# A change to a kernel

A Trainium2 kernel in raw Bass. Each change is traced through the code before it is run; then its result is given, and at the end why.

## The inputs

From the reference program:

~~~python
kernel_name = 'mk_gps_d2_gnn_r8_d6e15e'
~~~

The reference program's inputs, by name, type and shape:

~~~text
x: float32 [6250, 256]
src: int32 [200000]
dst: int32 [200000]
edge_type_8: int32 [200000]
L0_gnn_W: float32 [8, 256, 256]
L0_gnn_W_root: float32 [256, 256]
L0_gnn_bias: float32 [256]
L0_mix_Wqkv: float32 [256, 768]
L0_mix_Wproj: float32 [256, 256]
L0_mix_bproj: float32 [256]
L0_mix_ln_g: float32 [256]
L0_mix_ln_b: float32 [256]
L0_mix_Wg1: float32 [256, 64]
L0_mix_bg1: float32 [64]
L0_mix_Wg2: float32 [64, 256]
L0_mix_bg2: float32 [256]
L0_ffn_W_fx: float32 [256, 512]
L0_ffn_b_fx: float32 [512]
L0_ffn_W_x: float32 [256, 512]
L0_ffn_b_x: float32 [512]
L0_ffn_W_slice: float32 [64, 64]
L0_ffn_b_slice: float32 [64]
L0_ffn_W_q: float32 [64, 64]
L0_ffn_W_k: float32 [64, 64]
L0_ffn_W_v: float32 [64, 64]
L0_ffn_W_out: float32 [512, 256]
L0_ffn_b_out: float32 [256]
L0_ffn_temperature: float32 [1, 8, 1, 1]
L1_gnn_w_neigh: float32 [256, 256]
L1_gnn_w_self: float32 [256, 256]
L1_gnn_b_self: float32 [256]
L1_mix_Wqkv: float32 [1536, 256]
L1_mix_Wout: float32 [256, 512]
L1_mix_bout: float32 [256]
L1_ffn_router_w: float32 [8, 256]
L1_ffn_w1: float32 [8, 256, 256]
L1_ffn_b1: float32 [8, 256]
L1_ffn_w2: float32 [8, 256, 256]
L1_ffn_b2: float32 [8, 256]
~~~

## The kernel

This version passes the check below. Parts that the changes do not touch are left out, as marked.

~~~python
import concourse.bass as bass
from concourse import mybir
from contextlib import ExitStack
FP32 = mybir.dt.float32
BF16 = mybir.dt.bfloat16
I32 = mybir.dt.int32
U16 = mybir.dt.uint16
ALU = mybir.AluOpType
ACT = mybir.ActivationFunctionType
AX = mybir.AxisListType.X
P = 128
N = 6250
C = 256
KC = C // P
NT = -(-N // P)
# ... lines 16 to 18 left out
R = 8
ET = -(-E // P)
GRP = 4
G = -(-ET // GRP)
T = G * GRP
BPB = 4
NPR = -(-(G + NT - 1) // BPB) * BPB
NB = NPR // BPB
CPT = -(-NPR // NT)
# ... lines 28 to 32 left out
SEL = P // GRP + NT - 1
# ... lines 34 to 49 left out
SPB = 6
# ... lines 51 to 53 left out
def build(nc, x, src, dst, etype, gnn0_w, gnn0_root, gnn0_bias, mix_wqkv, mix_wq_t, mix_wproj, mix_bproj,
# ... lines 55 to 59 left out
    with ctx:
        sems = {}
        share = {}
        ended = {}
        def take_turns(lane, step, count):
# ... lines 65 to 73 stand in the diff
                "kv_k_mm kv_v_mm kv_sqk kv_sqv kv_v kv_ss kv_v1 kv_pv kv_root kv_inv kv_n1 kv_n2 kv_n3 kv_krs kv_kn "
                "kv_dots_mm kq_mm kq_add",
                "c_x3 c_st c_ag c_var c_rstd c_xn c_x4_t c_x4t c_x34 c_r c_r_mm"):
            for n_, step_ in enumerate(steps.split()):
                take_turns(f"tile_step_{n_}", step_, NT)
# ... lines 79 to 95 left out
        for lane, steps in (
                ("sum_mm", [("g0_sum_mm", NPR), ("g1_sum_mm", NPR)]),
                ("add", [("g0_add", NPR), ("g1_add", NPR)]),
                ("oh", [("g0_oh", NPR + 3), ("g1_oh", NPR + 2)]),
# ... lines 100 to 106 left out
                ("once_3", [("fs_tok_mm", 1), ("d_f_mm", KC)]),
                ("once_4", [("fs_tok", 4), ("w_comb", KC)]),
                ("once_5", [("fs_tokt_mm", 1), ("b_comb", 1)])):
# ... lines 110 to 120 stand in the diff
            for h in range(RS):
                take_turns(f"rows{h}", f"{step_}_rows{h}", 16 * GRP * len(range(h, G, RS)))
        def sem(name):
            name = share.get(name, (name, 0))[0]
            if name not in sems:
                sems[name] = ctx.enter_context(nc.semaphore(name))
            return sems[name]
# ... lines 128 to 133 left out
        y_table = dram("y_table", (NP * R, C))
        y_rows = y_table.rearrange("(n r) c -> n (r c)", r=R)
# ... lines 136 to 145 left out
        typ_t = sb("typ_t", [P, (NPR + 4) * GRP])
        win = sb("win", [1, NPR + 4], I32)
        cnt_at = sb("cnt_at", [1, NT * CPT], I32)
# ... lines 149 to 157 left out
        ident = sb("ident", [P, P])
        identb = sb("identb", [P, P], BF16)
        iota = sb("iota", [P, P])
        ones = sb("ones", [P, P])
# ... lines 162 to 173 left out
        bank = [ctx.enter_context(nc.psum_tensor(f"bank{i}", [P, 512], FP32)) for i in range(8)]
# ... lines 175 to 177 left out
            def take(self, cols, dt=FP32, parts=P):
                words_ = -(-cols // 2) if dt in (BF16, U16) else cols
                a = arena[0:parts, self.at:self.at + words_]
                self.at += words_
                assert self.at <= 30000, self.at
                return a if dt == FP32 else a.bitcast(dt)
        ar = Arena()
# ... lines 185 to 234 left out
        ar = Arena(sort_at)
        x_at = [ar.take(NPR + 4, BF16) for _ in range(TB)]
        x_sel = [ar.take(SEL * GRP).rearrange("p (n j) -> p n j", j=GRP) for _ in range(TB)]
        assert ar.at <= sort_at + 3 * ECOLS
        ar = Arena()
        w_all = ar.take(KC * R * C).rearrange("p (k n) -> p k n", k=KC)
        w_root = ar.take(KC * C).rearrange("p (k n) -> p k n", k=KC)
        w_k0 = ar.take(KC * C).rearrange("p (k n) -> p k n", k=KC)
# ... lines 243 to 246 left out
        lnb = ar.take(KC)
        lnb_b = ar.take(KC * P).rearrange("p (k n) -> p k n", k=KC)
        bg1_b = ar.take(64)
# ... lines 250 to 258 stand in the diff
        stats = [ar.take(6) for _ in range(2)]
        mv = [ar.take(2) for _ in range(2)]
        veps = [ar.take(16) for _ in range(2)]
        rstd = [ar.take(16) for _ in range(2)]
        gstats = [ar.take(6) for _ in range(2)]
        gmean = [ar.take(2) for _ in range(2)]
        xnt = [ar.take(C) for _ in range(2)]
        ysb = [ar.take(R * C) for _ in range(2)]
# ... lines 267 to 273 stand in the diff
        idx_s = ar.take(CH * GRP, I32)
        oh = [ar.take(GRP * P).rearrange("p (j n) -> p j n", j=GRP) for _ in range(4)]
        off_sq = [ar.take(GRP * P).rearrange("p (j n) -> p j n", j=GRP) for _ in range(2)]
        woh = [ar.take(GRP * P).rearrange("p (j n) -> p j n", j=GRP) for _ in range(2)]
        drow = [ar.take(GRP * P, U16) for _ in range(BPB)]
        tohb = [ar.take(GRP * R, BF16).rearrange("p (j n) -> p j n", j=GRP) for _ in range(BPB)]
        oht = [ar.take(GRP * P, BF16) for _ in range(BPB)]
        wsel = [ar.take(GRP * 3 * R).rearrange("p (j k n) -> p j k n", j=GRP, k=3) for _ in range(2)]
        wgt = [ar.take(GRP) for _ in range(2)]
        rc_rest = ar.take(NT * R).rearrange("p (w r) -> p w r", r=R)
        rc_part = ar.take(NT * R).rearrange("p (w r) -> p w r", r=R)
        ar = Arena(0)
# ... lines 286 to 291 left out
        bdc = ar.take(KC * P).rearrange("p (k n) -> p k n", k=KC)
        cden = ar.take(KC)
        assert ar.at <= KC * R * C
# ... lines 295 to 300 stand in the diff
        m_sig = ar.take(C)
        m_pr = ar.take(C)
        m_prt = ar.take(C)
# ... lines 304 to 309 left out
        assert ar.at <= after_norm0
        ar = Arena()
# ... lines 312 to 365 left out
        ar = Arena(after_a)
# ... lines 367 to 370 left out
        ar = Arena()
# ... lines 372 to 406 left out
        ar = Arena(kv_at)
# ... lines 408 to 421 left out
        ar = Arena(after_c)
# ... lines 423 to 429 left out
        ar = Arena(after_norm0)
# ... lines 431 to 439 left out
        ar = Arena(x4_at)
# ... lines 441 to 444 left out
        s_wt = [ar.take(2) for _ in range(SPB)]
        ar = Arena(after_c)
        assert ar.at <= after_norm0
        s_xt = [ar.take(C) for _ in range(3)]
# ... lines 449 to 451 left out
        def upto(step, value):
            return sem(step), value + share.get(step, (step, 0))[1]
        def due(value):
            return not isinstance(value, int) or value > 0
# ... lines 456 to 478 left out
        def is_last(t):
            return isinstance(t, int) and t == NT - 1
        def rows_of(t):
            return LAST if is_last(t) else P
# ... lines 483 to 494 left out
        def at(v, t):
            return v[:, t, :] if isinstance(t, int) else v[:, bass.ds(t, 1), :].rearrange("p a c -> p (a c)")
        def span(v, start, n):
            return v[:, start:start + n] if isinstance(start, int) else v[:, bass.ds(start, n)]
        def windows(eng, first, n, table=win, most=NT - 1):
            _, ws = nc.values_load_multi_w_load_instructions(
                span(table, first, n), engines=[eng.engine], min_val=0, max_val=most,
                skip_runtime_bounds_check_because="a target is below N, so its window is below NT")
            return list(ws)
# ... lines 504 to 698 left out
                sp.wait_ge(*upto("r_tiles", half + 1))
# ... lines 700 to 724 left out
        def _(pool):
# ... lines 726 to 758 left out
            for t, s, n in node_tiles(pool):
                pool.wait_ge(*upto("n0_var", t + 1))
                alone(pool)
                pool.tensor_tensor(rstd[s][:, 0:1], veps[s][:, 0:1], mhalf[:, 0:1], ALU.pow).then_inc(sem("n0_rstd"), 1)
                if not due(t):
                    pool.wait_ge(*upto("w0_in", 16 * 9))
                pool.tensor_copy(at(acc, t), bias0_b).then_inc(sem("n0_init"), 1)
            pool.wait_ge(*upto("n0_gvar", 1))
            pool.tensor_tensor(grstd[:, :], grstd[:, :], mhalf[:, 0:1].broadcast_to([P, NT]), ALU.pow).then_inc(sem("n0_grstd"), 1)
            pool.wait_ge(*upto("n0_grstd", 1))
            pool.wait_ge(*upto("n0_init", NT))
# ... lines 770 to 793 left out
            pool.iota(tok_i, pattern=[[P, NT]], base=0, channel_multiplier=1).then_inc(sem("zero_t"), 1)
# ... lines 795 to 797 left out
            def scatter(t):
                if t % RB == 0:
                    pool.wait_ge(*upto("r_pos", t // RB + 1))
# ... lines 801 to 834 left out
        def _(act):
            if phase_end(act):
                return
            for t, s, n in skewed(act):
                if s[0] is not None:
                    t_, s_, n_ = s
                    if due(16 * n_):
                        act.wait_ge(*upto(f"n0_y_out{s_}", 16 * n_))
                    for b_ in range(4):
                        act.wait_ge(*upto(f"n0_y_mm{b_}", t_ + 1))
                        act.activation(ysb[s_][:, 512 * b_:512 * b_ + 512], bank[b_][:, :], ACT.Copy).then_inc(sem("n0_y_act"), 1)
                if t[0] is not None:
# ... lines 847 to 853 stand in the diff
                    act.wait_ge(*upto("n0_xnt", t_ + 1))
                    alone(act)
                    act.dma_start(tile(xnt_d, t_), xnt[s_]).then_inc(sem(f"n0_xnt_out{s_}"), 16)
# ... lines 857 to 863 left out
            def load_keys(m):
                act.dma_start(m_xnt, tile(xnt_d, m)).then_inc(sem("m1_in"), 16)
            def load_queries(m, r):
                act.dma_start(m_xnt, tile(xnt_d, m)).then_inc(sem("m2_in"), 16)
# ... lines 868 to 871 left out
            for h, group in enumerate(windows(act, 0, BPB, grp, G - 1)):
                load_targets(group, h)
            for i, m1, m2 in gather_bodies(act):
                groups = windows(act, i * BPB + BPB, BPB, grp, G - 1)
                for h in range(BPB):
                    act.wait_ge(*upto("g0_oh", i * BPB + h + 1))
# ... lines 878 to 891 stand in the diff
                            act.wait_ge(*upto("m1_hg_t", m1))
                        act.activation(hg, g_b, ACT.Gelu, scale=-1.0).then_inc(sem("m1_hg"), 1)
                        act.wait_ge(*upto("m1_hg_t", m1 + 1))
                        if due(m1):
                            act.wait_ge(*upto("m1_hgt_out", 16 * m1))
                        act.activation(hgt, bank[4][0:64, C + 64:C + 64 + P], ACT.Copy).then_inc(sem("m1_hgt"), 1)
                        act.wait_ge(*upto("m1_hgt", m1 + 1))
                        alone(act)
                        act.dma_start(tile(hgt_d, m1), hgt).then_inc(sem("m1_hgt_out"), 16)
                        if is_last(m1):
                            act.wait_ge(*upto("m1_hgt_out", 16 * NT))
                            load_queries(0, P)
                    if m2 is not None and h == 0:
                        act.wait_ge(*upto("m2_g_mm", m2 + 1))
                        if due(m2):
                            act.wait_ge(*upto("m2_pr", m2))
                        act.activation(m_sig, bank[5][:, 0:C], ACT.Sigmoid).then_inc(sem("m2_sig"), 1)
                    if m2 is not None and h == 1:
                        if due(m2):
                            act.wait_ge(*upto("m2_out", m2))
                            alone(act)
                            act.dma_start(rows(xm_d, m2 - 1), m_out).then_inc(sem("m2_st"), 16)
                        if not is_last(m2):
                            act.wait_ge(*upto("m2_g_mm", m2 + 1))
                            alone(act)
                            act.wait_ge(*upto("m2_xb", m2 + 1))
                            alone(act)
                            load_queries(m2 + 1, LAST if isinstance(m2, int) and m2 == NT - 2 else P)
                    if m2 is not None and h == 2:
                        act.wait_ge(*upto("m2_prt_mm", m2 + 1))
                        if due(m2):
                            act.wait_ge(*upto("m2_f_mm", m2))
                        act.activation(m_prt, bank[2][:, 0:C], ACT.Copy).then_inc(sem("m2_prt"), 1)
            act.wait_ge(*upto("m2_out", NT))
# ... lines 926 to 929 left out
            for _, (tb, sb_, nb), (t_, s_, n_), (td, sd, nd) in deep():
                if td is not None:
# ... lines 932 to 934 left out
                    act.activation(a_swt[sd], bank[3][:, :], ACT.Copy).then_inc(sem("f1_swt"), 1)
                if tb is not None:
# ... lines 937 to 939 left out
                    act.activation(a_xnt[sb_], bank[0][:, 0:C], ACT.Copy).then_inc(sem("f1_xnt"), 1)
                if t_ is not None:
# ... lines 942 to 944 left out
                    act.activation(a_ex[s_], a_lg[s_], ACT.Exp).then_inc(sem("f1_ex"), 1)
# ... lines 946 to 956 left out
            for (t, s, n), (tb, sb_, nb), (t_, s_, n_) in stepped():
                if tb is not None:
# ... lines 959 to 962 left out
                    act.activation(a_xnt[sb_], bank[2][:, 0:C], ACT.Copy).then_inc(sem("f2_xnt"), 1)
                    act.wait_ge(*upto("f2_xnt", tb + 1))
                    act.dma_start(tile(xnt3_d, tb), a_xnt[sb_]).then_inc(sem(f"f2_xnt_out{sb_}"), 16)
                if t_ is not None:
                    act.wait_ge(*upto("f2_z_mm", t_ + 1))
                    if due(t_ - 1):
                        act.wait_ge(*upto(f"f2_z_out{s_}", 16 * n_))
                    act.activation(k_z[s_], bank[3][:, 0:C], ACT.Copy).then_inc(sem("f2_z"), 1)
# ... lines 971 to 1039 left out
            def activate(q, s, ex):
# ... lines 1041 to 1043 left out
                for f in range(KC):
                    bias = b1_c[:, bass.ds(ex, 1), f:f + 1].rearrange("p a k -> p (a k)")
# ... lines 1046 to 1060 left out
        def _(dve):
            step = [0]
            def chain(ins):
                step[0] += 1
                ins.then_inc(sem("dve_chain"), 1)
                dve.wait_ge(sem("dve_chain"), step[0])
# ... lines 1067 to 1150 left out
            for b_ in range(TB):
                n_ = min(SEL, NPR - P // GRP * b_)
                dve.scalar_tensor_tensor(x_sel[b_][:, 0:n_, :], p_grp1[:, P // GRP * b_:P // GRP * b_ + n_].unsqueeze(2).broadcast_to([P, n_, GRP]),
                                         x_grp1[:, b_:b_ + 1], x_sub.unsqueeze(1).broadcast_to([P, n_, GRP]),
                                         ALU.is_equal, ALU.mult).then_inc(sem("sel"), 1)
# ... lines 1156 to 1164 left out
            for b_ in range(TB):
                n_ = min(P, T - P * b_)
                dve.wait_ge(*upto("tables_mm", b_ + 1))
                dve.tensor_copy(idx_t[:, P * b_:P * b_ + n_], bank[b_ % 2][:, 0:n_]).then_inc(sem("tables"), 1)
            dve.wait_ge(*upto("sel_mm", 1))
            for k in range(4):
                n_ = min(P, NPR - P * k)
                dve.tensor_tensor(dl_t[:, GRP * P * k:GRP * (P * k + n_)].rearrange("p (n j) -> p n j", j=GRP),
                                  bank[k][:, 0:GRP * n_].rearrange("p (n j) -> p n j", j=GRP),
                                  p_base[:, P * k:P * k + n_].unsqueeze(2).broadcast_to([P, n_, GRP]), ALU.subtract).then_inc(sem("tables"), 1)
            dve.wait_ge(*upto("sel_mm", 2))
            for k in range(4):
                n_ = min(P, NPR - P * k)
                dve.tensor_copy(typ_t[:, GRP * P * k:GRP * (P * k + n_)], bank[4 + k][:, 0:GRP * n_]).then_inc(sem("tables"), 1)
# ... lines 1179 to 1182 left out
            for k in range(KC):
                dve.tensor_scalar(wg1[:, k, :], wg1_raw[:, k, :], lng[:, k:k + 1], None, ALU.mult).then_inc(sem("gate_w"), 1)
                dve.tensor_copy(lnb_b[:, k, :], lnb[:, k:k + 1].broadcast_to([P, P])).then_inc(sem("gate_w"), 1)
            dve.wait_ge(*upto("gate_w_mm", 2))
            chain(dve.tensor_copy(wg1_sum, bank[7][:, 0:64]))
            dve.tensor_tensor(gate_b, bank[6][:, 0:64], bg1_b, ALU.add).then_inc(sem("gate_b"), 1)
            dve.wait_ge(*upto("gate_b", 1))
# ... lines 1190 to 1198 left out
            def one_hots(v, wide, values, g):
                return dve.tensor_tensor(v, iota[:, 0:wide].unsqueeze(1).broadcast_to([P, GRP, wide]),
                                         span(values, g * GRP, GRP).unsqueeze(2).broadcast_to([P, GRP, wide]), ALU.is_equal)
            def to_count(t, ks):
                for k in ks:
                    g = t * CPT + k
# ... lines 1205 to 1216 stand in the diff
                        dve.wait_ge(*upto("n0_t", t_ - 1))
                    dve.tensor_scalar(xn[s_][:, 0:C], xin[s_], mv[s_][:, 0:1], rstd[s_][:, 0:1], ALU.subtract, ALU.mult).then_inc(sem("n0_xn"), 1)
                    to_count(t_, (2, 3))
                    dve.wait_ge(*upto("n0_xn", t_ + 1))
                    if due(t_ - 1):
                        dve.wait_ge(*upto("n0_gmv", t_ - 1))
                    dve.bn_stats(gstats[s_], xn[s_][:, 0:C]).then_inc(sem("n0_gst"), 1)
                    dve.wait_ge(*upto("n0_gst", t_ + 1))
                    alone(dve)
                    dve.bn_aggr(gmean[s_], gstats[s_]).then_inc(sem("n0_gag"), 1)
                    dve.wait_ge(*upto("n0_gag", t_ + 1))
                    dve.tensor_copy(at(gmv, t_), gmean[s_]).then_inc(sem("n0_gmv"), 1)
                if s[0] is not None:
# ... lines 1230 to 1246 stand in the diff
            chain(dve.tensor_scalar(rdeg[:, :], rdeg[:, :], 1.0, None, ALU.max))
            chain(dve.tensor_copy(degm[:, :], rdeg[:, :]))
            chain(dve.reciprocal(rdeg[:, :], rdeg[:, :]))
            chain(dve.tensor_scalar(cnt[:, :, :], cnt[:, :, :], 1.0, None, ALU.max))
            chain(dve.reciprocal(cnt[:, :, :], cnt[:, :, :]))
            rest = cnt[:, :, :]
            for k in range(3):
                part = rc3[:, :, R * k:R * k + R]
                chain(dve.tensor_copy(part, rest))
                if k < 2:
                    chain(dve.tensor_copy(rc_part, part))
                    chain(dve.tensor_tensor(rc_rest, rest, rc_part, ALU.subtract))
# ... lines 1259 to 1261 left out
            def add_sum(pre, p, w, h):
                if isinstance(p, int) and p < 0:
# ... lines 1264 to 1273 left out
            def targets(g, h):
# ... lines 1275 to 1277 left out
                dve.tensor_scalar(oht[h], drow[h], col(node_at, g), None, ALU.is_equal).then_inc(sem("g0_oh"), 1)
            def relations(g, h):
                if due(g - BPB + 1):
                    dve.wait_ge(*upto("g0_wsel", g - BPB + 1))
                one_hots(tohb[h], R, typ_t, g).then_inc(sem("g0_toh"), 1)
            def select(g, h):
                b_ = h % 2
                dve.wait_ge(*upto("g0_toh", g + 1))
# ... lines 1286 to 1288 left out
                dve.tensor_tensor(wsel[b_], tohb[h].unsqueeze(2).broadcast_to([P, GRP, 3, R]),
                                  bank[7][:, 0:GRP * 3 * R].rearrange("p (j k n) -> p j k n", j=GRP, k=3), ALU.mult).then_inc(sem("g0_wsel"), 1)
            def weights(g, h):
# ... lines 1292 to 1295 left out
                dve.tensor_reduce(wgt[b_], wsel[b_].rearrange("p j k n -> p j (k n)"), AX, ALU.add).then_inc(sem("g0_wgt"), 1)
# ... lines 1297 to 1299 left out
                for j in range(GRP):
                    dve.tensor_scalar(woh[b_][:, j, :], iota[:, :], span(dl_t, g * GRP + j, 1), wgt[b_][:, j:j + 1],
                                      ALU.is_equal, ALU.mult).then_inc(sem("g0_woh"), 1)
            for g in range(3):
                targets(g, g)
                relations(g, g)
            select(0, 0)
# ... lines 1307 to 1314 stand in the diff
                    dve.tensor_copy(m_v.rearrange("p (k n) -> p k n", k=KC)[:, :, 0:P],
                                    bank[5][:, 0:C].rearrange("p (k n) -> p k n", k=KC)).then_inc(sem("m1_v"), 1)
                    dve.wait_ge(*upto("g0_add", added))
# ... lines 1318 to 1324 stand in the diff
                        dve.wait_ge(*upto("m1_hg", m))
# ... lines 1326 to 1335 stand in the diff
                    for k in range(KC):
                        dve.tensor_copy(w_qc[:, k, :], bank[4 + k][:, 0:C]).then_inc(sem("m_qc"), 1)
            def mixer_queries(m, h):
                r = rows_of(m)
                if h == 0:
                    dve.wait_ge(*upto("m2_in", 48 * (m + 1)))
                    if due(m):
                        dve.wait_ge(*upto("m2_out", m))
                    dve.tensor_tensor(m_xb[0:r, :], m_x[0:r, :], bproj_b[0:r, :], ALU.add).then_inc(sem("m2_xb"), 1)
                if h == 1:
                    dve.wait_ge(*upto("m2_sig", m + 1))
                    if due(m):
                        dve.wait_ge(*upto("m2_prt_mm", m))
                    dve.tensor_tensor(m_pr, m_sig, bank[4][:, 0:C], ALU.mult).then_inc(sem("m2_pr"), 1)
                if h == 3:
                    dve.wait_ge(*upto("m2_f_mm", m + 1))
                    dve.wait_ge(*upto("m2_xb", m + 1))
                    if due(m):
                        dve.wait_ge(*upto("m2_st", 16 * m))
                    dve.tensor_tensor(m_out, m_xb, bank[3][:, 0:C], ALU.add).then_inc(sem("m2_out"), 1)
# ... lines 1356 to 1361 stand in the diff
                    g = i * BPB + h
                    relations(g + 3, (h + 3) % BPB)
# ... lines 1364 to 1366 left out
                    add_sum("g0", g - 1, ws[h], (h + 3) % BPB)
# ... lines 1368 to 1375 left out
            add_sum("g0", NPR - 1, windows(dve, NPR - 1, 1)[0], 3)
# ... lines 1377 to 1386 left out
            dve.tensor_copy(bx3, bx_c.unsqueeze(2).broadcast_to([P, 4, 3])).then_inc(sem("rtemp"), 1)
            chain(dve.tensor_scalar(rtemp_r, temp_c, 0.1, 5.0, ALU.max, ALU.min))
            dve.reciprocal(rtemp_r, rtemp_r).then_inc(sem("rtemp"), 1)
# ... lines 1390 to 1392 left out
            for k in range(KC):
                dve.tensor_tensor(heads(w_log[:, k, :]), heads(bank[k][:, :]), rtemp_b.unsqueeze(2).broadcast_to([P, 8, 64]), ALU.mult).then_inc(sem("w_log"), 1)
# ... lines 1395 to 1398 left out
            for (t, s, n), (tb, sb_, nb), (t_, s_, n_), _ in deep():
                if tb is not None:
# ... lines 1401 to 1404 left out
                    dve.tensor_scalar(a_xn[tb % 4][:, 0:C], acc[:, tb, :], a_mv[sb_][:, 0:1], a_rstd[sb_], ALU.subtract, ALU.mult).then_inc(sem("f1_xn"), 1)
                if t_ is not None:
# ... lines 1407 to 1410 left out
                    dve.tensor_reduce(a_max[s_], heads(lg[:, :]), AX, ALU.max).then_inc(sem("f1_mx"), 1)
# ... lines 1412 to 1414 left out
                    dve.tensor_tensor(heads(a_lg[s_]), heads(lg[:, :]), a_max[s_].unsqueeze(2).broadcast_to([P, 8, 64]), ALU.subtract).then_inc(sem("f1_lg"), 1)
# ... lines 1416 to 1421 left out
                if t_ is not None:
                    dve.wait_ge(*upto("f1_ex", t_ + 1))
                    dve.tensor_reduce(a_sum[s_], heads(a_ex[s_]), AX, ALU.add).then_inc(sem("f1_sm"), 1)
                    dve.wait_ge(*upto("f1_sm", t_ + 1))
                    dve.reciprocal(a_rsum[s_], a_sum[s_]).then_inc(sem("f1_rs"), 1)
# ... lines 1427 to 1430 left out
                    dve.tensor_tensor(heads(a_sw[s_]), heads(a_ex[s_]), a_rsum[s_].unsqueeze(2).broadcast_to([P, 8, 64]), ALU.mult).then_inc(sem("f1_sw"), 1)
# ... lines 1432 to 1554 left out
            for i, m1, m2 in gather_bodies(dve):
                ws = sum_windows(i)
# ... lines 1557 to 1621 left out
                        dve.tensor_tensor(seen[:, b_ + 1, :], seen[:, b_, :], seen_f, ALU.add).then_inc(sem("r_sel"), 1)
                    else:
                        dve.tensor_copy(seen[:, b_ + 1, :], seen_f).then_inc(sem("r_sel"), 1)
# ... lines 1625 to 1637 left out
                    dve.tensor_tensor(x4_all[:, slots, C + 3], rb[4], rb[5], ALU.mult).then_inc(sem("r_pos"), 1)
# ... lines 1639 to 1661 left out
                dve.tensor_tensor(ours(tile_row, 0), r_row, iota[0:1, 0:NSH], ALU.add).then_inc(sem("r_tiles"), 1)
# ... lines 1663 to 1703 left out
            def weigh(q, h):
                row = s_x[h % 3]
                dve.scalar_tensor_tensor(s_wt[h][:, 0:1], row[:, C + 1:C + 2], col(code, q), row[:, C + 2:C + 3], ALU.is_equal, ALU.mult).then_inc(sem("s_wt"), 1)
                dve.tensor_copy(s_tok[h], row.bitcast(I32)[:, C:C + 1]).then_inc(sem("s_wt"), 1)
                dve.wait_ge(*upto("s_wt", 3 * q + 2))
                dve.tensor_tensor(s_wt[h][:, 1:2], s_wt[h][:, 0:1], row[:, C + 3:C + 4], ALU.add).then_inc(sem("s_wt"), 1)
            dve.wait_ge(*upto("w_moe_in", 64))
            for i in expert_tiles(dve):
                ex = windows(dve, i * SPB, SPB, tile_exp, NE - 1)
                for h in range(SPB):
                    q = i * SPB + h
                    dve.wait_ge(*upto("s_t_mm", q + 1))
                    if due(q - 2):
                        dve.wait_ge(*upto("s_h_mm", q - 2))
                    dve.tensor_copy(s_xt[h % 3], bank[h % 2][:, 0:C]).then_inc(sem("s_xt"), 1)
# ... lines 1719 to 1722 left out
            dve.wait_ge(*upto("s_wt", 3 * NST))
# ... lines 1724 to 1727 left out
        def _(pe):
            mm = pe.matmul
            def transposes(dst_, src_, n_=KC):
                for k in range(n_):
                    last = pe.transpose(dst_[:, P * k:P * k + P], src_[:, P * k:P * k + P], ident[:, :])
                return last
# ... lines 1734 to 1739 left out
            with pe.If(unsorted > 0):
                pe.wait_ge(*upto("q_start", 3))
                for w in target_windows(pe):
# ... lines 1743 to 1747 left out
                    mm(bank[5][0:EROWS, 1:2], ones[0:EROWS, 0:EROWS], total, start=True, stop=True).then_inc(sem("q_offs_mm"), 1)
# ... lines 1749 to 1757 left out
            for b_ in range(TB):
                if due(b_ - 1):
                    pe.wait_ge(*upto("tables", b_ - 1))
                mm(bank[b_ % 2][:, 0:P], r_idx[:, P * b_:P * b_ + P], ident[:, :], start=True, stop=True).then_inc(sem("tables_mm"), 1)
# ... lines 1762 to 1764 left out
            for v, b0_ in ((r_dst, 0), (r_typ, 4)):
# ... lines 1766 to 1768 left out
                for b_ in range(TB):
                    p0, p1 = P // GRP * b_, min(P // GRP * b_ + SEL, NPR)
                    for k in range(p0 // P, (p1 - 1) // P + 1):
                        a_, z_ = max(p0, P * k), min(p1, P * k + P)
                        last = mm(bank[b0_ + k][:, GRP * (a_ - P * k):GRP * (z_ - P * k)], v[:, P * b_:P * b_ + P],
                                  x_sel[b_][:, a_ - p0:z_ - p0, :].rearrange("p n j -> p (n j)"), start=False, stop=False, skip_group_check=True)
# ... lines 1775 to 1778 left out
            for k in range(KC):
                last = mm(bank[7][:, 0:64], ones[:, :], wg1[:, k, :], start=k == 0, stop=k == KC - 1)
            last.then_inc(sem("gate_w_mm"), 1)
            for k in range(KC):
                last = mm(bank[6][:, 0:64], lnb_b[:, k, :], wg1_raw[:, k, :], start=k == 0, stop=k == KC - 1)
            last.then_inc(sem("gate_w_mm"), 1)
# ... lines 1785 to 1801 stand in the diff
                    t_, s_, n_ = s
                    pe.wait_ge(*upto("n0_xnt", t_ + 1))
                    for b_ in range(4):
                        if due(t_):
                            pe.wait_ge(*upto("n0_y_act", 4 * (t_ - 1) + b_ + 1))
                        for k in range(KC):
                            last = mm(bank[b_][:, :], xnt[s_][:, P * k:P * k + P], w_all[:, k, 512 * b_:512 * b_ + 512], start=k == 0, stop=k == KC - 1)
                        last.then_inc(sem(f"n0_y_mm{b_}"), 1)
                if tc is not None:
                    t_, s_, n_ = t
                    pe.wait_ge(*upto("n0_xn", t_ + 1))
# ... lines 1813 to 1833 stand in the diff
                pe.wait_ge(*upto(f"{pre}_landed", (group & 511) + 1))
                alone(pe)
                slot = group & (RS - 1)
# ... lines 1837 to 1842 left out
            def look(g, h, w):
# ... lines 1844 to 1846 left out
                for j in range(GRP):
                    last = mm(bank[7][:, 3 * R * j:3 * R * (j + 1)], oht[h][:, P * j:P * j + P], at(rc3, w), start=True, stop=True)
                last.then_inc(sem("g0_look_mm"), 1)
            ws = windows(pe, 0, 2)
            for g in range(2):
                look(g, g, ws[g])
            def mixer_keys(m, h):
# ... lines 1854 to 1864 stand in the diff
                    if due(m):
                        pe.wait_ge(*upto("m1_v", m))
                        pe.wait_ge(*upto("m1_root", m))
                    for k in range(KC):
                        mm(bank[5][:, 0:C], m_xnt[:, P * k:P * k + P], w_v0[:, k, :], start=k == 0, stop=k == KC - 1)
                    for k in range(KC):
# ... lines 1871 to 1885 stand in the diff
            def mixer_context(h):
                if h == 1:
                    pe.wait_ge(*upto("w_mix_in", 80))
                    pe.wait_ge(*upto("m_bdc", KC))
                    pe.wait_ge(*upto("m1_hgt", NT))
                    pe.wait_ge(*upto("m1_root", NT))
                    pe.wait_ge(*upto("m1_v", NT))
                    for i_ in range(KC):
                        for j in range(KC):
                            last = mm(bank[4 + i_][:, P * j:P * j + P], w_qt[:, j, P * i_:P * i_ + P], bdc[:, j, :], start=True, stop=True)
                        last.then_inc(sem("m_qc_mm"), 1)
            def mixer_queries(m, h):
                if h == 0:
# ... lines 1899 to 1901 left out
                    if due(m):
                        pe.wait_ge(*upto("m2_pr", m))
                        pe.wait_ge(*upto("m2_sig", m))
# ... lines 1905 to 1907 left out
                    mm(bank[5][:, 0:C], m_hgt, wg2, start=False, stop=True).then_inc(sem("m2_g_mm"), 1)
                if h == 2:
                    pe.wait_ge(*upto("m2_pr", m + 1))
                    if due(m):
                        pe.wait_ge(*upto("m2_prt", m))
                    transposes(bank[2], m_pr).then_inc(sem("m2_prt_mm"), 1)
                if h == 3:
                    pe.wait_ge(*upto("m2_prt", m + 1))
                    if due(m):
                        pe.wait_ge(*upto("m2_out", m))
                    for k in range(KC):
                        last = mm(bank[3][:, 0:C], m_prt[:, P * k:P * k + P], w_proj[:, k, :], start=k == 0, stop=k == KC - 1)
                    last.then_inc(sem("m2_f_mm"), 1)
            for i, m1, m2 in gather_bodies(pe):
                ws = windows(pe, i * BPB + 2, BPB)
# ... lines 1923 to 1942 left out
            mm(bank[2][:, 0:8], ones[0:1, :], rtemp_r, start=True, stop=True).then_inc(sem("wl_mm"), 1)
# ... lines 1944 to 2112 left out
                last.then_inc(sem("r_rank_mm"), 1)
# ... lines 2114 to 2129 left out
                    mm(bank[5][:, 0:8], ones_b[:, :], seen[:, HB, :], start=True, stop=True).then_inc(sem("r_count_mm"), 1)
            ranks(NBT - 1)
            pe.wait_ge(*upto("r_tiles", 1))
            mm(bank[5][:, 8:16], ones_b[:, :], seen[:, NBT, :], start=True, stop=True).then_inc(sem("r_count_mm"), 1)
            pe.wait_ge(*upto("r_tiles", 2))
# ... lines 2135 to 2141 left out
                transposes(bank[h % 2], s_x[h % 3][:, 0:C]).then_inc(sem("s_t_mm"), 1)
# ... lines 2143 to 2151 left out
                last.then_inc(sem("s_h_mm"), 1)
# ... lines 2153 to 2208 left out
~~~

## The check

Each version is built for the chip and then run in the instruction-level simulator with its race detector on. The run must end, and the outputs must be finite and agree with the reference within bounds. A version can fail by a data race, a semaphore race, a deadlock, NaN or inf, wrong values, a read of memory that it has not written, or a refusal by the build. The simulator fills memory that was never written with NaN and refuses most reads of bytes that still belong to an earlier tile.

## Change 1, to the kernel above

~~~diff
--- before.py
+++ after.py
@@ -65,9 +65,9 @@
             share[step] = (lane, ended.get(lane, 0))
             ended[lane] = ended.get(lane, 0) + count
         for steps in (
-                "n0_t n0_xnt n0_xn n0_var n0_rstd n0_init n0_gst n0_gag n0_gmv n0_st n0_ag n0_km n0_km_mm "
+                "n0_t n0_xnt n0_xn n0_var n0_rstd n0_init n0_gst n0_gag n0_gmv n0_st n0_ag "
                 "n0_y_mm0 n0_y_mm1 n0_y_mm2 n0_y_mm3",
-                "m1_k_mm m1_v_mm m1_ek m1_v m1_ctx_mm m1_root m1_ga m1_gate m1_hg m1_hg_t m1_hgt m2_xb m2_g_mm m2_sig m2_pr m2_prt_mm m2_prt m2_f_mm m2_out",
+                "m1_k_mm m1_v_mm m1_red m1_low m1_gap m1_old m1_ekt m1_ekt_mm m1_acc m1_ek m1_v m1_ctx_mm m1_root m1_ga m1_gate m1_hg m1_hg_t m1_hgt m2_xb m2_g_mm m2_sig m2_pr m2_prt_mm m2_prt m2_f_mm m2_out",
                 "f1_x1 f1_st f1_ag f1_var f1_rstd f1_xn f1_t f1_xnt f1_l_mm f1_mx f1_lg f1_ex f1_sm f1_rs f1_sw "
                 "f1_swt_mm f1_swt f1_u_mm",
                 "f2_o_mm f2_x2 f2_st f2_ag f2_var f2_rstd f2_xn f2_t f2_xnt f2_z_mm f2_z f2_keep",
@@ -110,11 +110,11 @@
             for step_, count_ in steps:
                 take_turns(lane, step_, count_)
         for lane, first, count_, then_ in (
-                ("early_0", "ct_oh", 2 * NT * CPT, "s_t_mm"), ("early_1", "ct_mm", NT * CPT, "s_xt"), ("early_2", "g0_toh", NPR + 3, "s_h_mm"),
+                ("early_0", "ct_oh", NT * CPT, "s_t_mm"), ("early_1", "ct_mm", NT * CPT, "s_xt"), ("early_2", "g0_toh", NPR + 3, "s_h_mm"),
                 ("early_3", "g0_look_mm", NPR + 2, "s_h"), ("early_4", "g0_wsel", NPR + 1, "s_y_mm"), ("early_5", "g0_wgt", NPR + 1, "s_y"),
                 ("early_6", "edges_in", 48, "s_out"), ("early_7", "w0_in", 16 * 9, "w_moe_in"), ("early_8", "gate_w", 4, "s_t"),
-                ("early_9", "gate_w_mm", 2, "s_wt"), ("early_a", "gate_b", 1, "r_sel"), ("early_b", "kmax", 1, "r_pos"),
-                ("early_c", "kmax_mm", 1, "r_rank_mm"), ("early_d", "negmax", 1, "r_tiles"), ("early_e", "zerob", 1, "r_count_mm")):
+                ("early_9", "gate_w_mm", 2, "s_wt"), ("early_a", "gate_b", 1, "r_sel"), ("early_b", "kmax", 0, "r_pos"),
+                ("early_c", "kmax_mm", 0, "r_rank_mm"), ("early_d", "negmax", 0, "r_tiles"), ("early_e", "zerob", 1, "r_count_mm")):
             take_turns(lane, first, count_)
             take_turns(lane, then_, 0)
         for step_ in ("g0", "g1"):
@@ -250,9 +250,6 @@
         wg1_sum = ar.take(64)
         gate_b = ar.take(64)
         bias0_b = ar.take(C)
-        kmax = ar.take(NT * KC).rearrange("p (t k) -> p t k", k=KC)
-        kmax1 = ar.take(KC)
-        negmax = ar.take(C, FP32, 1)
         after_weights0 = ar.at
         xin = [ar.take(C) for _ in range(2)]
         xn = [ar.take(C + 1) for _ in range(2)]
@@ -267,7 +264,7 @@
         after_norm0 = max(ar.at, 13400)
         ar = Arena(after_norm0)
         c_oh = [ar.take(GRP * P, BF16).rearrange("p (j n) -> p j n", j=GRP) for _ in range(CPT)]
-        c_toh = [ar.take(GRP * R, BF16).rearrange("p (j n) -> p j n", j=GRP) for _ in range(CPT)]
+        c_toh = [ar.take(CPT * GRP * R, BF16).rearrange("p (j n) -> p j n", n=R) for _ in range(2)]
         zerob = ar.take(512, BF16)
         ar = Arena(after_norm0)
         ring = ar.take(RS * GRP * C)
@@ -295,6 +292,13 @@
         ar = Arena(after_weights0)
         m_xnt = ar.take(C)
         m_ek = ar.take(C)
+        m_ekt = ar.take(C)
+        m_ctx = ar.take(KC * (P + 1)).rearrange("p (k n) -> p k n", k=KC)
+        m_red = ar.take(KC)
+        m_low = ar.take(KC)
+        m_old = ar.take(KC)
+        m_gap = ar.take(KC)
+        m_keep = ar.take(KC)
         m_v = ar.take(2 * (P + 1))
         m_hgt = ar.take(P, FP32, 64)
         m_x = ar.take(C)
@@ -847,7 +851,7 @@
                     t_, s_, n_ = t
                     act.wait_ge(*upto("n0_t", t_ + 1))
                     if due(t_ - 1):
-                        act.wait_ge(*upto("n0_km_mm", t_ - 1))
+                        act.wait_ge(*upto("n0_y_mm3", t_ - 1))
                     if due(16 * n_):
                         act.wait_ge(*upto(f"n0_xnt_out{s_}", 16 * n_))
                     act.activation(xnt[s_], bank[4][:, 0:C], ACT.Copy).then_inc(sem("n0_xnt"), 1)
@@ -878,14 +882,21 @@
                     alone(act)
                     load_targets(groups[h], h)
                     if m1 is not None and h == 1:
-                        act.wait_ge(*upto("m1_k_mm", m1 + 1))
+                        act.wait_ge(*upto("m1_gap", m1 + 1))
                         if due(m1):
-                            act.wait_ge(*upto("m1_ctx_mm", m1))
-                        act.activation(m_ek, bank[4][:, 0:C], ACT.Exp).then_inc(sem("m1_ek"), 1)
+                            act.wait_ge(*upto("m1_ekt_mm", m1))
+                        for k in range(KC):
+                            act.activation(m_ekt[:, P * k:P * k + P], bank[4][:, P * k:P * k + P], ACT.Exp, bias=m_low[:, k:k + 1]).then_inc(sem("m1_ekt"), 1)
+                        act.activation(m_keep, m_gap, ACT.Exp).then_inc(sem("m1_ekt"), 1)
                         act.wait_ge(*upto("m1_v_mm", m1 + 1))
                         alone(act)
                         if not is_last(m1):
                             load_keys(m1 + 1)
+                    if m1 is not None and h == 2:
+                        act.wait_ge(*upto("m1_ekt_mm", m1 + 1))
+                        if due(m1):
+                            act.wait_ge(*upto("m1_ctx_mm", m1))
+                        act.activation(m_ek, bank[6][:, 0:C], ACT.Copy).then_inc(sem("m1_ek"), 1)
                     if m1 is not None and h == 3:
                         act.wait_ge(*upto("m1_gate", m1 + 1))
                         if due(m1):
@@ -1205,12 +1216,15 @@
                     if due(g - CPT + 1):
                         dve.wait_ge(*upto("ct_mm", g - CPT + 1))
                     one_hots(c_oh[k], P, dl_t, g).then_inc(sem("ct_oh"), 1)
-                    one_hots(c_toh[k], R, typ_t, g).then_inc(sem("ct_oh"), 1)
             dve.memset(zerob, 0.0).then_inc(sem("zerob"), 1)
             for t, s, n in skewed(dve):
                 if t[0] is not None:
                     t_, s_, n_ = t
                     variance("n0", xin[s_], stats[s_], mv[s_], veps[s_][:, 0:1], t_, (f"n0_in{s_}", 16 * (n_ + 1)))
+                    if due(t_ - 1):
+                        dve.wait_ge(*upto("ct_mm", CPT * (t_ - 1)))
+                    dve.tensor_tensor(c_toh[s_], iota[:, 0:R].unsqueeze(1).broadcast_to([P, CPT * GRP, R]),
+                                      span(typ_t, t_ * (CPT * GRP), CPT * GRP).unsqueeze(2).broadcast_to([P, CPT * GRP, R]), ALU.is_equal).then_inc(sem("ct_toh"), 1)
                     to_count(t_, (0, 1))
                     dve.wait_ge(*upto("n0_rstd", t_ + 1))
                     if due(t_ - 1):
@@ -1230,17 +1244,10 @@
                     t_, s_, n_ = s
                     if t[0] is not None:
                         to_count(t[0], (4, 5, 6, 7, 8))
-                    dve.wait_ge(*upto("n0_km_mm", t_ + 1))
-                    dve.tensor_reduce(at(kmax, t_), bank[6][:, 0:C].rearrange("p (k n) -> p k n", k=KC)[:, :, 0:rows_of(t_)],
-                                      AX, ALU.max).then_inc(sem("n0_km"), 1)
                 elif t[0] is not None:
                     to_count(t[0], (4, 5, 6, 7, 8))
             dve.wait_ge(*upto("n0_gmv", NT))
             dve.tensor_scalar(grstd[:, :], gmv[:, :, 1], EPS, None, ALU.add).then_inc(sem("n0_gvar"), 1)
-            dve.wait_ge(*upto("n0_km", NT))
-            dve.tensor_reduce(kmax1, kmax.rearrange("p t k -> p k t"), AX, ALU.max).then_inc(sem("kmax"), 1)
-            dve.wait_ge(*upto("kmax_mm", 1))
-            dve.tensor_scalar(negmax, bank[0][0:1, 0:C], -1.0, None, ALU.mult).then_inc(sem("negmax"), 1)
             dve.wait_ge(*upto("ct_mm", NT * CPT))
             chain(dve.tensor_copy(cnt[:, :, :], bank[7][:, 0:NT * R].rearrange("p (w r) -> p w r", r=R)))
             chain(dve.tensor_reduce(rdeg[:, :], cnt[:, :, :], AX, ALU.add))
@@ -1307,8 +1314,28 @@
             weights(0, 0)
             def gmv_at(m):
                 return gmv[:, m, 0:1] if isinstance(m, int) else gmv[:, bass.ds(m, 1), 0:1].rearrange("p a k -> p (a k)")
+            def context_so_far(m):
+                dve.wait_ge(*upto("m1_ctx_mm", m))
+                dve.wait_ge(*upto("m1_ekt", 3 * m))
+                for k in range(KC):
+                    dve.scalar_tensor_tensor(m_ctx[:, k, :], m_ctx[:, k, :], m_keep[:, k:k + 1], bank[2 + k][:, 0:P + 1],
+                                             ALU.mult, ALU.add).then_inc(sem("m1_acc"), 1)
             def mixer_keys(m, h, added):
+                if h == 0 and due(m):
+                    context_so_far(m)
                 if h == 1:
+                    r = rows_of(m)
+                    dve.wait_ge(*upto("m1_k_mm", m + 1))
+                    dve.tensor_reduce(m_red, bank[4][:, 0:C].rearrange("p (k n) -> p k n", k=KC)[:, :, 0:r], AX, ALU.max, negate=True).then_inc(sem("m1_red"), 1)
+                    dve.wait_ge(*upto("m1_red", m + 1))
+                    if due(m):
+                        dve.wait_ge(*upto("m1_ekt", 3 * m))
+                    dve.tensor_tensor(m_low, m_old, m_red, ALU.min).then_inc(sem("m1_low"), 1)
+                    dve.wait_ge(*upto("m1_low", m + 1))
+                    dve.tensor_tensor(m_gap, m_low, m_old, ALU.subtract).then_inc(sem("m1_gap"), 1)
+                    dve.wait_ge(*upto("m1_gap", m + 1))
+                    dve.tensor_copy(m_old, m_low).then_inc(sem("m1_old"), 1)
+                    dve.wait_ge(*upto("m1_old", m + 1))
                     dve.wait_ge(*upto("m1_v_mm", m + 1))
                     if due(m):
                         dve.wait_ge(*upto("m1_ctx_mm", m))
@@ -1318,7 +1345,7 @@
                     dve.tensor_tensor(at(acc, m), at(acc, m), bank[5][:, C:2 * C], ALU.add).then_inc(sem("m1_root"), 1)
                     dve.wait_ge(*upto("m1_root", m + 1))
                 if h == 2:
-                    dve.wait_ge(*upto("m1_ek", m + 1))
+                    dve.wait_ge(*upto("m1_k_mm", m + 1))
                     dve.scalar_tensor_tensor(g_a, wg1_sum, gmv_at(m), bank[4][:, C:C + 64], ALU.mult, ALU.subtract).then_inc(sem("m1_ga"), 1)
                     dve.wait_ge(*upto("m1_ga", m + 1))
                     if due(m):
@@ -1326,10 +1353,11 @@
                     dve.scalar_tensor_tensor(g_b, g_a, col(grstd, m), gate_b, ALU.mult, ALU.subtract).then_inc(sem("m1_gate"), 1)
             def mixer_context(h):
                 if h == 0:
-                    dve.wait_ge(*upto("m1_ctx_mm", NT))
+                    context_so_far(NT)
+                    dve.wait_ge(*upto("m1_acc", KC * NT))
                     for k in range(KC):
-                        chain(dve.reciprocal(cden[:, k:k + 1], bank[2 + k][:, P:P + 1]))
-                        chain(dve.tensor_scalar(bdc[:, k, :], bank[2 + k][:, 0:P], cden[:, k:k + 1], None, ALU.mult))
+                        chain(dve.reciprocal(cden[:, k:k + 1], m_ctx[:, k, P:P + 1]))
+                        chain(dve.tensor_scalar(bdc[:, k, :], m_ctx[:, k, 0:P], cden[:, k:k + 1], None, ALU.mult))
                         dve.tensor_tensor(bdc[:, k, :], bdc[:, k, :], bd32[:, :], ALU.mult).then_inc(sem("m_bdc"), 1)
                 if h == 2:
                     dve.wait_ge(*upto("m_qc_mm", 2))
@@ -1356,6 +1384,8 @@
             for k in range(KC):
                 c_ = (P + 1) * k + P
                 dve.memset(m_v[:, c_:c_ + 1], 1.0).then_inc(sem("m1_ones"), 1)
+            chain(dve.memset(m_ctx, 0.0))
+            chain(dve.memset(m_old, 1e30))
             for i, m1, m2 in gather_bodies(dve):
                 ws = sum_windows(i)
                 for h in range(BPB):
@@ -1785,17 +1815,18 @@
             pe.wait_ge(*upto("gate_b", 1))
             pe.wait_ge(*upto("zerob", 1))
             mm(bank[7][:, :], zerob[:, 0:P], zerob, start=True, stop=False, skip_group_check=True)
-            def count(t, ks, ws):
+            def count(t, ks, ws, s):
                 for k in ks:
                     g = t * CPT + k
-                    pe.wait_ge(*upto("ct_oh", 2 * g + 2))
+                    pe.wait_ge(*upto("ct_oh", g + 1))
+                    pe.wait_ge(*upto("ct_toh", t + 1))
                     for j in range(GRP):
                         last = mm(bank[7][:, bass.ds(ws[k - ks[0]], R)],
-                                  c_oh[k][:, j, :], c_toh[k][:, j, :], start=False, stop=False, skip_group_check=True)
+                                  c_oh[k][:, j, :], c_toh[s][:, GRP * k + j, :], start=False, stop=False, skip_group_check=True)
                     last.then_inc(sem("ct_mm"), 1)
-            def count_beside(t, ks):
+            def count_beside(t, ks, s):
                 if t is not None:
-                    count(t, ks, windows(pe, t * CPT + ks[0], len(ks), cnt_at, (NT - 1) * R))
+                    count(t, ks, windows(pe, t * CPT + ks[0], len(ks), cnt_at, (NT - 1) * R), s)
             for t, s, n in skewed(pe):
                 tc = t[0]
                 if s[0] is not None:
@@ -1813,21 +1844,9 @@
                     if due(t_):
                         pe.wait_ge(*upto("n0_xnt", t_))
                     transposes(bank[4], xn[s_]).then_inc(sem("n0_t"), 1)
-                    count_beside(tc, (0, 1, 2, 3))
-                if s[0] is not None:
-                    t_, s_, n_ = s
-                    if due(t_):
-                        pe.wait_ge(*upto("n0_km", t_))
-                    for m in range(KC):
-                        for k in range(KC):
-                            last = mm(bank[6][:, P * m:P * m + P], w_k0[:, k, P * m:P * m + P], xnt[s_][:, P * k:P * k + P], start=k == 0, stop=k == KC - 1)
-                    last.then_inc(sem("n0_km_mm"), 1)
-                count_beside(tc, (4, 5, 6, 7, 8))
-            pe.wait_ge(*upto("kmax", 1))
+                    count_beside(tc, (0, 1, 2, 3), t[1])
+                count_beside(tc, (4, 5, 6, 7, 8), t[1])
             pe.wait_ge(*upto("n0_y_act", 4 * NT))
-            for k in range(KC):
-                last = mm(bank[0][0:1, P * k:P * k + P], kmax1[:, k:k + 1], ident[:, :], start=True, stop=True)
-            last.then_inc(sem("kmax_mm"), 1)
             if phase_end(pe):
                 return
             def sum_rows(pre, p, group, lhs, h):
@@ -1854,11 +1873,11 @@
                 if h == 0:
                     pe.wait_ge(*upto("m1_in", 16 * (m + 1)))
                     if due(m):
-                        pe.wait_ge(*upto("m1_ek", m))
+                        pe.wait_ge(*upto("m1_ekt", 3 * m))
                         pe.wait_ge(*upto("m1_hgt", m))
-                    mm(bank[4][:, 0:C], ones[0:1, :], negmax, start=True, stop=False)
-                    for k in range(KC):
-                        mm(bank[4][:, 0:C], m_xnt[:, P * k:P * k + P], w_k0[:, k, :], start=False, stop=k == KC - 1)
+                    for n_ in range(KC):
+                        for k in range(KC):
+                            mm(bank[4][:, P * n_:P * n_ + P], w_k0[:, k, P * n_:P * n_ + P], m_xnt[:, P * k:P * k + P], start=k == 0, stop=k == KC - 1)
                     for k in range(KC):
                         last = mm(bank[4][:, C:C + 64], m_xnt[:, P * k:P * k + P], wg1[:, k, :], start=k == 0, stop=k == KC - 1)
                     last.then_inc(sem("m1_k_mm"), 1)
@@ -1871,15 +1890,21 @@
                         last = mm(bank[5][:, C:2 * C], m_xnt[:, P * k:P * k + P], w_root[:, k, :], start=k == 0, stop=k == KC - 1)
                     last.then_inc(sem("m1_v_mm"), 1)
                 if h == 2:
+                    pe.wait_ge(*upto("m1_ekt", 3 * m + 3))
+                    if due(m):
+                        pe.wait_ge(*upto("m1_ek", m))
+                    transposes(bank[6], m_ekt).then_inc(sem("m1_ekt_mm"), 1)
+                if h == 3:
                     r = rows_of(m)
+                    if due(m):
+                        pe.wait_ge(*upto("m1_acc", KC * m))
                     pe.wait_ge(*upto("m1_ek", m + 1))
                     pe.wait_ge(*upto("m1_v", m + 1))
                     pe.wait_ge(*upto("m1_ones", KC))
                     for k in range(KC):
                         last = mm(bank[2 + k][:, 0:P + 1], m_ek[0:r, P * k:P * k + P], m_v[0:r, (P + 1) * k:(P + 1) * (k + 1)],
-                                  start=isinstance(m, int) and m == 0, stop=is_last(m), skip_group_check=True)
+                                  start=True, stop=True)
                     last.then_inc(sem("m1_ctx_mm"), 1)
-                if h == 3:
                     pe.wait_ge(*upto("m1_hg", m + 1))
                     alone(pe)
                     pe.transpose(bank[4][0:64, C + 64:C + 64 + P], hg, ident[:, :]).then_inc(sem("m1_hg_t"), 1)
~~~

### Trace

1. Hunks in order.
   - Step lists: `n0_km n0_km_mm` removed; `m1_red m1_low m1_gap m1_old m1_ekt m1_ekt_mm m1_acc` added to the mixer list.
   - Early lanes: `ct_oh` halved to NT*CPT; `kmax`, `kmax_mm`, `negmax` set to 0.
   - SBUF: `kmax`, `kmax1`, `negmax` dropped; `c_toh` becomes two wide buffers; `m_ekt`, `m_ctx`, `m_red`, `m_low`, `m_old`, `m_gap`, `m_keep` added.
   - ACT: the `xnt` reuse wait moves to `n0_y_mm3`; the Exp runs on transposed keys in bank 4 into `m_ekt`; a Copy moves bank 6 to `m_ek`.
   - DVE: `ct_toh` once per tile; maxima removed; running minimum, `context_so_far` and `m_ctx`; the `m1_ga` wait changes.
   - PE: `count` takes `s`; the maxima matmuls go; transposed keys go to bank 4, transposes to bank 6, and per-tile contexts to banks 2 and 3.

2. Arithmetic of the running softmax. N = 6250, so NT = 49 and the last tile has 106 rows. `chain(dve.memset(m_old, 1e30))` precedes the loop. At m = 0, `m_red` is the negated maximum, `m_low = min(1e30, m_red)`, `m_gap` is about -1e30, and Exp gives `m_keep` = 0. `m_ctx` was zeroed, so `m_ctx*0 + bank` is the tile's own context. At m = 1 the gap is at most 0, so the old context shrinks by the right factor. On the last tile the reduce takes 0:106 and the context matmul takes `m_ek[0:r]`. The maths holds.

3. Orientation. `w_k0[:, k, P*n_:...]` is stationary and `m_xnt` is moving, so bank 4 holds channels on partitions and tokens on the free axis. The bias `m_low[:, k:k+1]` is then per channel, and the transposes into bank 6 restore tokens on partitions. Each output block is closed by its own start and stop before the next one starts. A later start clears only written bits, not data, so the finished blocks keep their values.

4. Counting in n0. Can PE read `c_toh[s]` while DVE rewrites it? The slot is rewritten for t after `ct_mm >= 9*(t-1)`, which covers tile t-2, the previous user of that slot. The read waits for `ct_toh >= t+1`. `ct_oh` has one increment per group, and the wait is g+1. The name `ct_toh` is new and appears in no printed list, so it gets its own semaphore at base 0. The two waits match their producers.

5. `xnt` reuse. The removed `n0_km_mm` wait protected `xnt[s]` against the key maxima matmuls, which are gone. The remaining readers are the y matmuls. `n0_y_mm3 >= t_-1` means that tile t_-2 is finished, and PE issues bank 3 last, with matmuls completing in program order.

6. Context banks. PE writes banks 2 and 3 at h = 3 after `m1_acc >= 2*m`. DVE reads them after `m1_ctx_mm >= m`, at the next h = 0 or in `mixer_context`. `m_keep` is read after `m1_ekt >= 3*m`. Does ACT overwrite `m_keep` for m before DVE has used the value of m-1? ACT waits for `m1_gap >= m+1`, which DVE issues after `context_so_far(m)`. The DVE queue is strict FIFO and several waited DVE operations lie between, so this is a minor suspicion.

7. Bank 4 readers. `m1_ga` used to wait for `m1_ek`, which came after ACT had read bank 4. It now waits only for `m1_k_mm`. ACT's Exp on `bank[4][:, P*k:...]` waits for `m1_gap >= m+1`, and DVE reads `bank[4][:, C:C+64]` after `m1_k_mm >= m+1`. Does anything printed make DVE wait for `m1_ekt >= 3*m+3` in between? DVE next waits for `m1_v_mm`, `m1_ctx_mm >= m` and `g0_add`, and none of those requires this tile's Exp. The Trainium skill's page on PSUM says ScalarE and VectorE on one bank and quadrant collide even when both only read, on disjoint columns too. Several waits of the gather body are left out, so the printed lines leave a possible bank conflict.

8. Semaphore lanes. `take_turns` records `share[step] = (lane, ended)` and adds `count`; the lists call it with `NT` for each step in lane `tile_step_{n_}`. Do the new names increment once per tile? `m1_ekt` increments KC + 1 = 3 times per tile: two Exp calls and the `m_keep` call. `m1_acc` increments KC = 2 times per tile.

9. Positions. The mixer list counts `m1_k_mm` 0, `m1_v_mm` 1, `m1_red` 2, `m1_low` 3, `m1_gap` 4, `m1_old` 5, `m1_ekt` 6, `m1_ekt_mm` 7, `m1_acc` 8. In the n0 list position 6 is `n0_gst` and position 8 is `n0_gmv`, 49 each. So both `m1_ekt` and `m1_acc` start at base 49, and their own waits, for example 49 + 3m, are right within the phase.

10. Next users. In the f1 list position 6 is `f1_t` and position 8 is `f1_l_mm`. Each gets base 49 + 49 = 98. By then lane 6 stands at 49 + 147 = 196 and lane 8 at 49 + 98 = 147. `upto("f1_t", 1)` asks for 99, already passed by 97. Even the last f1 tile asks for 98 + 49 = 147, still below 196. For `f1_l_mm` the last target is also 147, met before any logit matmul.

11. Could a left-out line set the counts right? The bodies of `take_turns` and the list loop are printed. The diff changes none of the left-out lines, and these names are new with it, so no left-out line can carry a corrected count for them. The old mixer steps in the printed code increment once per tile; multi-increment steps such as `n0_y_act` are not in these lists. Nothing closes this one.

12. Effect. In phase f1, ACT copies `bank[0][:, 0:C]` to `a_xnt[sb_]` after PE's transposes, and DVE reduces `lg` after the logit matmuls. The exact wait lines are left out, but any wait for `f1_t` or `f1_l_mm` is empty for all 49 tiles. The readers are then unordered against PE's writes to the same PSUM bank. The f2 steps at these positions inherit a base of 147 and are early as well: `f2_t` asks for 148 onward while lane 6 already holds 196.

13. Other kinds of failure. Waits that are met too early do not hang. Increments on each lane come from successive phases, so the first symptom should be unordered access rather than ambiguous increments. Stale logits would give wrong values only if the race went unreported. SBUF growth is about 1.1 K words inside an arena already reaching 13400; it cannot be formed exactly and is small. Seven longer lanes add few semaphores.

14. Weighing. The lane miscount from steps 8 to 12 holds on every schedule and lets f1 readers run beside PE's writes. The bank 4 overlap of step 7 is possible earlier and is of the same kind. The forecast is a data race.

Verdict before the run: it fails with a data race (chance of passing: 4 in 100).

### Result

The version failed with a data race.

~~~text
PsumBankConflict: PSUM bank conflict (core 0): DVE READ(bank4) and the earlier Activation READ(bank4) both use PSUM bank 4, partitions 0-31, and nothing orders them: the earlier instruction is Activation instruction #303 and engine DVE is only synchronized with Activation instructions through #294.
Prior Instruction I-4151 : ACT Activation out=[dt.float32@arena_set+7236:[[30000, 128], [1, 128]]] in=[dt.float32@bank4_set+128:[[512, 128], [1, 128]], dt.float32@arena_set+7625:[[30000, 128], [1, 1]], 1, 0] func=ActivationFunctionType.Exp  update:S[tile_step_6]++1
Current Instruction I-8006 : DVE TensorScalarPtr wait:S[tile_step_0]>=50 out=[dt.float32@arena_set+9554:[[30000, 128], [1, 64]]] in=[dt.float32@arena_set+6212:[[30000, 128], [1, 64]], dt.float32@gmv_set:[[98, 128], [1, 1]], dt.float32@bank4_set+256:[[512, 128], [1, 64]]] op0=AluOpType.mult reverse0=False op1=AluOpType.subtract reverse1=False apply_transpose=False is_tensor_scalar_addr=False is_scalar_tensor_tensor=True is_tensor_tensor_scan=False negate_second_output=False  update:S[tile_step_13]++1
~~~

## Trying a fix

Step 7 found this: the second Exp reads `bank4` at column 128, while `m1_ga`, waiting only for `tile_step_0` at 50, reads it at column 256. DVE must wait for `m1_ekt`. Steps 8 to 12 found a second slip, mended too: lane counts for three and KC increments per tile.

~~~diff
--- before.py
+++ after.py
@@ -76,5 +76,5 @@
                 "c_x3 c_st c_ag c_var c_rstd c_xn c_x4_t c_x4t c_x34 c_r c_r_mm"):
             for n_, step_ in enumerate(steps.split()):
-                take_turns(f"tile_step_{n_}", step_, NT)
+                take_turns(f"tile_step_{n_}", step_, NT * {"m1_ekt": KC + 1, "m1_acc": KC}.get(step_, 1))
         for s in range(2):
             take_turns(f"load_{s}", f"n0_in{s}", 16 * (NT // 2 + 1 - s))
@@ -1346,5 +1346,5 @@
                     dve.wait_ge(*upto("m1_root", m + 1))
                 if h == 2:
-                    dve.wait_ge(*upto("m1_k_mm", m + 1))
+                    dve.wait_ge(*upto("m1_ekt", 3 * m + 3))
                     dve.scalar_tensor_tensor(g_a, wg1_sum, gmv_at(m), bank[4][:, C:C + 64], ALU.mult, ALU.subtract).then_inc(sem("m1_ga"), 1)
                     dve.wait_ge(*upto("m1_ga", m + 1))
~~~

The third `m1_ekt` increment follows both Exp reads, and those follow `m1_k_mm` through `m1_gap`, so DVE reads bank 4 after PE and ACT. ACT needs only the DVE work of h == 1 for it, so no cycle forms. Lanes 6 and 8 now end at 196 and 147, the bases of `f1_t` and `f1_l_mm`. What remains is a hidden conflict over bank 6 or the moved mixer tiles in left-out lines; a pass is likelier than not. Chance of passing: 77 in 100.

The patched version passed the check.

The run confirms that the two hunks together pass; the patched version was not run on a chip. The `m1_ekt` wait cures the fault, but also covers the `m_keep` Exp, which reads no PSUM: by the code `3 * m + 2` would do, though that was not run. The overlap of `m1_ga` with the Exps is given up. The recount was not tested alone. "ACT needs only the DVE work of h == 1" is false: ACT also waits for `g0_oh`.

## Why change 1 failed

The deciding rule, from the message and the Trainium skill's page on PSUM, is that ScalarE and VectorE may not overlap on one bank and quadrant, even with two reads of disjoint columns; on a chip that raises an error and corrupts data. In the passing kernel the `m1_ek` wait protected the read of `m1_ga`, since `m1_ek` was then the Exp that read bank 4. The change moved the Exps under `m1_ekt`, made `m1_ek` a Copy of bank 6, and let `m1_ga` wait for `m1_k_mm`, which orders it after PE's matmuls but not after the Exps. A wait for the new `m1_ek` would still have come after them, through `m1_ekt_mm`; the fault is the replaced wait.

The trace in hindsight. The forecast was right. Step 7 names the exact pair, but left it "possible" because waits were left out; the result settles it. Step 14 put the lane miscount first; the message shows the bank 4 pair met first.

The miscount of steps 8 to 11 is real by the code; its symptom was not run. The patched version counts `m1_ekt` and `m1_acc` in full.

Step 12, "`f2_t` asks for 148 onward while lane 6 already holds 196", is false: position 6 is `f2_xn`, `f2_t` is at 7, and lane 6 would hold 245 after f1.

Step 13, "about 1.1 K words", is false: the new mixer buffers take 256 + 258 + 10 = 524, and `c_toh` adds 144.

Step 6's `m_keep` doubt was no race in the check: the patched version keeps those lines and passed with the race detector on. Step 5's "The remaining readers are the y matmuls" leaves out the DMA of `xnt[s_]` to `xnt_d`, which the kept wait for `n0_xnt_out` covers.

To carry over. When a change moves a PSUM read under another step name, or replaces a wait with an earlier one, recheck every wait that used the old name, including one guarding only disjoint columns of the same bank. Also recount increments per tile for any new step put on a shared semaphore lane.
